# A change to a kernel

A Trainium2 kernel in Tile. Each change is traced through the code before it is run; then its result is given, and at the end why.

## The inputs

The reference program's inputs, by name, type and shape:

~~~text
L0_attn_a_x: float32 [4, 1024, 128]
L0_attn_a_Wk: float32 [128, 128]
L0_attn_a_Wq: float32 [128, 128]
L0_attn_a_Wv: float32 [128, 128]
L0_attn_a_Wo: float32 [128, 128]
L0_attn_a_bo: float32 [128]
L0_attn_a_kln_w: float32 [8]
L0_attn_a_kln_b: float32 [8]
L0_attn_a_qln_w: float32 [8]
L0_attn_a_qln_b: float32 [8]
L0_attn_b_ternary_factor_u: float32 [1024, 128]
L0_attn_b_ternary_factor_v: float32 [1024, 128]
L0_ffn_ln1_g: float32 [128]
L0_ffn_ln1_b: float32 [128]
L0_ffn_attn_w: float32 [128, 128]
L0_ffn_ln2_g: float32 [128]
L0_ffn_ln2_b: float32 [128]
L0_ffn_gate_w: float32 [8, 128]
L0_ffn_gate_proj: float32 [8, 512, 128]
L0_ffn_up_proj: float32 [8, 512, 128]
L0_ffn_down_proj: float32 [8, 128, 512]
~~~

## The kernel

This version passes the check below. Parts that the changes do not touch are left out, as marked.

~~~python
import math
from contextlib import ExitStack
import concourse.bass as bass
import concourse.tile as tile
from concourse import mybir
from concourse._compat import with_exitstack
from concourse.masks import make_identity
F32 = mybir.dt.float32
F32R = mybir.dt.float32r
BF16 = mybir.dt.bfloat16
I32 = mybir.dt.int32
U32 = mybir.dt.uint32
AF = mybir.ActivationFunctionType
ALU = mybir.AluOpType
AX = mybir.AxisListType
PSUM = bass.MemoryType.PSUM
DRAM = bass.MemoryType.DRAM
P = 128
EPS = 1e-5
MASKED = -1e30
B, T, E = 4, 1024, 128
NT = T // P
H, D = 16, 8
HS = 4
HP = 32
C, R = 16, 64
NPAIR = C // 2
SCALE = 0.03125
NE, INTER = 8, 512
NFC = INTER // P
TOP = 2
GB = 2
GT = GB * NT
SLOTS = GT * TOP + NE - 1
CH = 512
TC = CH // P
HL = 4
LATE = 5
class Plan:
    def __init__(self):
        self.events, self.streams = [], []
    def spread(self, start, end, costs, steps):
        if isinstance(costs, int):
            costs = [1] * costs
        self.streams.append(steps)
        done, pace = 0, (end - start) / sum(costs)
        for c in costs:
            self.events.append((start + (done + c / 2) * pace, len(self.events), steps))
            done += c
    def at(self, time, what):
        def once():
            yield what
        self.spread(time, time, 1, once())
    def run(self):
        for _, _, steps in sorted(self.events, key=lambda e: e[:2]):
            next(steps)()
        for steps in self.streams:
            assert next(steps, None) is None
@with_exitstack
def kernel_body(
    ctx: ExitStack,
    tc: tile.TileContext,
    x: bass.AP,
    wq: bass.AP,
# ... lines 65 to 86 left out
):
    nc = tc.nc
    plan = Plan()
    const = ctx.enter_context(tc.tile_pool(name="const", bufs=1))
    ps_m = ctx.enter_context(tc.tile_pool(name="ps_m", bufs=1, space=PSUM))
    xs = const.tile([P, B * NT, E], F32, name="xs")
    xv = x.rearrange("b (t p) e -> p b t e", p=P)
    ov = out.rearrange("b (t p) e -> p b t e", p=P)
    for lo in range(0, NT, TC):
        nc.sync.dma_start(out=xs[:, lo : lo + TC, :], in_=xv[:, 0, lo : lo + TC])
    wqkv = const.tile([P, 3, E], F32, name="wqkv")
    for n, w in enumerate((wq, wk, wv)):
        nc.scalar.dma_start(out=wqkv[:, n, :], in_=w)
    hw_in = const.tile([P, 2, D], F32, name="hw_in")
    hb_in = const.tile([P, 2, D], F32, name="hb_in")
# ... lines 102 to 107 left out
    wo_sb = const.tile([P, E], F32, name="wo_sb")
    nc.sync.dma_start(out=wo_sb, in_=wo)
    bo_sb = const.tile([P, E], F32, name="bo_sb")
    nc.sync.dma_start(out=bo_sb, in_=bo.partition_broadcast(P))
    lnp = const.tile([P, 4], F32, name="lnp")
    for n, v in enumerate((ln1_g, ln1_b, ln2_g, ln2_b)):
        nc.sync.dma_start(out=lnp[:, n : n + 1], in_=v.unsqueeze(1))
    aw_sb = const.tile([P, E], F32, name="aw_sb")
    nc.sync.dma_start(out=aw_sb, in_=attn_wT)
    gw_sb = const.tile([P, NE], F32, name="gw_sb")
    nc.sync.dma_start(out=gw_sb, in_=gate_wT)
    ident = const.tile([P, P], F32, name="ident")
    make_identity(nc, ident)
    ident_r = const.tile([P, P], F32R, name="ident_r")
    nc.vector.tensor_copy(ident_r, ident)
    ident16 = const.tile([P, P], BF16, name="ident16")
    nc.vector.tensor_copy(ident16, ident)
    mask16 = const.tile([P, P], BF16, name="mask16")
    nc.gpsimd.memset(mask16, 0.0)
    nc.gpsimd.affine_select(
        out=mask16,
        in_=mask16,
# ... lines 130 to 135 left out
    rank = const.tile([P, NE], F32, name="rank")
    ones16 = const.tile([P, P], BF16, name="ones16")
    above = const.tile([P, P], BF16, name="above")
    steps_1 = const.tile([P, P], F32, name="steps_1")
    steps_p = const.tile([P, SLOTS + 1], F32, name="steps_p")
    lane = const.tile([P, 1], F32, name="lane")
    tile_of = const.tile([P, GT * TOP], F32, name="tile_of")
    base_e = const.tile([P, TC], F32, name="base_e")
    neg_half = const.tile([P, 1], F32, name="neg_half")
    nc.gpsimd.memset(neg_half, -0.5)
    def constants():
        nc.gpsimd.memset(base_e, math.e)
        nc.gpsimd.memset(ones16, 1.0)
        nc.gpsimd.affine_select(
            out=above,
            in_=ones16,
# ... lines 152 to 163 left out
        ):
            nc.gpsimd.iota(
                dst,
                pattern=pattern,
                base=base,
                channel_multiplier=channel,
                allow_small_or_imprecise_dtypes=True,
            )
    def pools_from(*specs):
        stack = ExitStack()
        got = [
            stack.enter_context(
                tc.tile_pool(name=n, bufs=bufs, space=space, side=side, reuse_waits="tile")
                if space is not None
                else tc.tile_pool(name=n, bufs=bufs, side=side, reuse_waits="tile")
            )
            for n, bufs, space, side in specs
        ]
        return got, stack.close
    def split(hi, lo, src):
        nc.vector.tensor_copy(hi, src)
        nc.vector.tensor_tensor(lo, src, hi.bitcast(F32), ALU.subtract)
    def inv_std(dst, var):
        nc.vector.tensor_scalar_add(dst, var, EPS)
        half = neg_half
        for k in range(1, len(dst.shape) - 1):
            half = half.unsqueeze(k)
        nc.gpsimd.tensor_tensor(dst, dst, half.to_broadcast(list(dst.shape)), ALU.pow)
    def layer_norm(dst, src, apply=None):
        n = src.shape[1]
        st = ln.tile([P, NT, 6], F32, name="ln_st")
        mv = ln.tile([P, NT, 2], F32, name="ln_mv")
        rs = ln.tile([P, NT], F32, name="ln_rs")
# ... lines 197 to 201 left out
        for t in range(n):
            (apply or nc.vector).tensor_scalar(
# ... lines 204 to 206 left out
                rs[:, t : t + 1],
                op0=ALU.subtract,
                op1=ALU.mult,
            )
    def turned(src, half, evacuate, pool=None):
        first = src(half * TC)
        r = first.dtype == F32R
        ps = (pool or ps_m).tile([P, CH], first.dtype, name="ps_tr", tag="misc")
        for k in range(TC):
            t = src(half * TC + k)
            nc.tensor.transpose(ps[:, k * P : (k + 1) * P], t, ident_r if r else ident)
        evacuate(slice(half * CH, (half + 1) * CH), ps.bitcast(F32) if r else ps)
    HALVES = range(NT // TC)
    ln = ctx.enter_context(tc.tile_pool(name="ln", bufs=2))
    def attention():
        units = [(b, s) for b in range(B) for s in range(H // HS)]
        end = len(units)
        (one, two, exps), close_main = pools_from(
            ("a_one", 1, None, "left"), ("a_two", 2, None, "left"), ("a_exp", 4, None, "left")
        )
# ... lines 227 to 232 left out
        hw = one.tile([P, 2, H, D], F32, name="hw")
        hb = one.tile([P, 2, H, D], F32, name="hb")
# ... lines 235 to 237 left out
        for n in range(2):
            w = wqkv[:, n, :].rearrange("p (h d) -> p h d", d=D)
            mean = one.tile([P, H], F32, name="w_mean")
            nc.vector.tensor_reduce(mean, w, AX.X, ALU.add)
            nc.vector.tensor_scalar_mul(mean, mean, 1.0 / D)
            nc.vector.tensor_tensor(w, w, mean.unsqueeze(2).to_broadcast([P, H, D]), ALU.subtract)
        qps = [r_one.tile([P, NT, HS, HP], F32R, name=f"pad_q{n}") for n in range(2)]
        kps = [r_one.tile([P, NT, HS, HP], F32R, name=f"pad_k{n}") for n in range(2)]
        vps = [one.tile([P, NT, HS, HP], F32, name=f"pad_v{n}") for n in range(2)]
        kzs = [
            [p.tile([P, T], F32R, name=f"kz{n}{g}") for g in range(HS)]
            for n, p in enumerate((r_one, one))
        ]
        for n in range(2):
            for t in (kps[n], qps[n], *kzs[n]):
                nc.vector.memset(t.bitcast(F32), 0.0)
            nc.vector.memset(vps[n], 0.0)
            nc.gpsimd.memset(kps[n][:, :, :, 3 * D : 3 * D + 2].bitcast(F32), 1.0)
            nc.gpsimd.memset(vps[n][:, :, :, D : D + 1], 1.0)
        qkvs, outs, sets = {}, {}, {}
        def project(b):
            qkv = qkvs[b] = r_two.tile([P, NT, 3 * E], F32, name="qkv")
            def norm(half):
                lo = b * NT + half * TC
                layer_norm(xn, xs[:, lo : lo + TC, :], nc.gpsimd if b else None)
            def product(t):
                ps = ps_m.tile([P, CH], F32, name="ps_qkv", tag="misc")
                nc.tensor.matmul(
                    ps[:, : 3 * E],
                    nT[:, t % TC * P : (t % TC + 1) * P],
                    wqkv.rearrange("p n e -> p (n e)"),
                    start=True,
                    stop=True,
                )
                nc.scalar.copy(qkv[:, t, :], ps[:, : 3 * E])
                sq = r_two.tile([P, 2 * H, D], F32, name="h_sq")
                nc.scalar.activation(sq, ps[:, : 2 * E].rearrange("p (g d) -> p g d", d=D), AF.Square)
                nc.vector.tensor_reduce(rs[:, t], sq, AX.X, ALU.add)
            def root():
                nc.vector.tensor_scalar(rs, rs, 1.0 / D, EPS, op0=ALU.mult, op1=ALU.add)
                nc.vector.reciprocal(rs, rs)
                nc.scalar.activation(rs, rs, AF.Sqrt)
            def heads(lo, n):
                g = 2 * H
                flat = qkv[:, lo : lo + n, : 2 * E]
                qk = flat.rearrange("p t (g d) -> p t g d", d=D)
                eng = nc.gpsimd if b else nc.vector
                nc.vector.tensor_tensor(
                    qk, qk, rs[:, lo : lo + n].unsqueeze(3).to_broadcast([P, n, g, D]), ALU.mult
                )
                for w, op in ((hw, ALU.mult), (hb, ALU.add)):
                    w = w.rearrange("p n h d -> p (n h d)").unsqueeze(1)
                    eng.tensor_tensor(flat, flat, w.to_broadcast([P, n, 2 * E]), op)
            rs = r_one.tile([P, NT, 2 * H], F32, name="h_rs")
            for half in HALVES:
                xn = r_two.tile([P, TC, E], F32, name="xn")
                nT = r_two.tile([P, CH], F32, name="nT")
                yield lambda: norm(half)
                yield lambda: turned(
                    lambda t: xn[:, t % TC, :],
                    half,
                    lambda c, ps: nc.scalar.copy(nT, ps),
                )
                for t in range(half * TC, (half + 1) * TC):
                    yield lambda: product(t)
            yield root
            for lo in range(0, NT, 2):
                yield lambda: heads(lo, 2)
        def own(n, which):
            b, s = units[n]
            c0 = which * E + s * HS * D
            return qkvs[b][:, :, c0 : c0 + HS * D].rearrange("p t (g d) -> p t g d", d=D)
        def fill(n):
            qp, kp = qps[n % 2], kps[n % 2]
            def block(pad, k):
                return pad[:, :, :, k * D : (k + 1) * D]
            split(block(kp, 0), block(kp, 1), own(n, 1))
            nc.gpsimd.tensor_copy(block(kp, 2), block(kp, 0).bitcast(F32))
            split(block(qp, 0), block(qp, 2), own(n, 0))
            nc.gpsimd.tensor_copy(block(qp, 1), block(qp, 0).bitcast(F32))
            nc.gpsimd.memset(qp[:, :, :, 3 * D : 3 * D + 2].bitcast(F32), 0.0)
        def fill_values(n):
            nc.gpsimd.tensor_copy(vps[n % 2][:, :, :, :D], own(n, 2))
        def head_set(n):
            kz, qp, kp = kzs[n % 2], qps[n % 2], kps[n % 2]
            kT = r_one.tile([P, T], F32R, name="kT")
            qT = r_one.tile([P, T], F32R, name="qT")
            qmT = two.tile([P, T], F32R, name="qmT")
            mx = two.tile([P, NT, HS, 2], F32, name="mx")
            neg = two.tile([P, NT, HS], F32, name="neg")
            sets[n] = (kz, qmT)
            def turn(pad, half, evacuate):
                turned(lambda t: pad[:, t].rearrange("p g d -> p (g d)"), half, evacuate)
            def apart(half, g):
                r, c = slice(g * HP, (g + 1) * HP), slice(half * CH, (half + 1) * CH)
                nc.scalar.copy(kz[g][r, c], kT[r, c].bitcast(F32))
            def maxima(i, pair, c0, cw, diagonal):
                for g in (2 * pair, 2 * pair + 1):
                    ps = ps_mx.tile([P, CH], F32, name="ps_max")
                    nc.tensor.matmul(
                        ps[:, :cw],
                        qT[:, i * P : (i + 1) * P],
                        kz[g][:, c0 : c0 + cw],
                        start=True,
                        stop=not diagonal,
                    )
                    if diagonal:
                        nc.tensor.matmul(ps[:, cw - P : cw], ident16, mask16, start=False, stop=True)
                    nc.vector.tensor_reduce(
                        mx[:, i, g : g + 1, c0 // CH], ps[:, :cw].unsqueeze(1), AX.X, ALU.max
                    )
            def finish(half):
                tiles = slice(half * TC, (half + 1) * TC)
                m = mx[:, tiles, :, 0]
                if half:
                    nc.vector.tensor_tensor(m, m, mx[:, tiles, :, 1], ALU.max)
                nc.vector.tensor_scalar_mul(neg[:, tiles], m, -1.0)
                split(qp[:, tiles, :, 3 * D], qp[:, tiles, :, 3 * D + 1], neg[:, tiles])
            for half in HALVES:
                yield lambda: turn(kp, half, lambda c, ps: nc.scalar.copy(kT[:, c], ps))
                yield lambda: turn(qp, half, lambda c, ps: nc.scalar.copy(qT[:, c], ps))
            for half in HALVES:
                for g in range(HS):
                    yield lambda: apart(half, g)
            for half in HALVES:
                for i in range(half * TC, (half + 1) * TC):
                    w = (i + 1) * P
# ... lines 365 to 368 left out
                yield lambda: finish(half)
                yield lambda: turn(qp, half, lambda c, ps: nc.vector.tensor_copy(qmT[:, c], ps))
        late, avs = [], {}
        def weigh(n):
            b, s = units[n]
            if s == 0:
                outs[b] = two.tile([P, NT, E], F32, name="o_tok")
            def scores(c, j, pair):
# ... lines 377 to 379 left out
                ex = exps.tile([P, 2, CH], F32, name="ex")
                for i in range(2):
                    ps = ps_sc.tile([P, CH], F32, name="ps_s")
                    nc.tensor.matmul(
                        ps[:, off:],
                        kz[2 * pair + i][:, j * P : (j + 1) * P],
                        qmT[:, c * CH + off : (c + 1) * CH],
                        start=True,
                        stop=not diagonal,
                    )
                    if diagonal:
                        nc.tensor.matmul(
                            ps[:, off : off + P], mask16, ident16, start=False, stop=True
                        )
                    nc.scalar.activation(ex[:, i, off:], ps[:, off:], AF.Exp)
                late.append((n, c, j, pair, off, ex))
                if pair and len(late) > 3:
                    values()
            for c in HALVES:
                for j in range(TC * (c + 1)):
                    for pair in range(2):
                        yield lambda: scores(c, j, pair)
        def values():
            pairs = [late.pop(0) for _ in range(2)]
            n, c, j, _, off, _ = pairs[0]
            if (n, c) not in avs:
                avs[n, c] = ps_av.tile([P, CH], F32, name="ps_av")
# ... lines 407 to 416 left out
        def divide(n, c):
            b, s = units[n]
            av = two.tile([P, CH], F32, name="av_sb")
            nc.scalar.copy(av, avs.pop((n, c)))
            def scaled(_, ps):
                pv = ps.rearrange("p (t g d) -> p t g d", t=TC, d=HP)
                rc = two.tile([P, TC, HS], F32, name="rc")
                nc.vector.reciprocal(rc, pv[:, :, :, D])
                nc.vector.tensor_tensor(
                    outs[b][:, c * TC : (c + 1) * TC, s * HS * D : (s + 1) * HS * D].rearrange(
                        "p t (g d) -> p t g d", d=D
                    ),
                    pv[:, :, :, :D],
                    rc.unsqueeze(3).to_broadcast([P, TC, HS, D]),
                    ALU.mult,
                )
            turned(lambda t: av[:, t * P : (t + 1) * P], 0, scaled)
        def project_out(b):
            oT = one.tile([P, T], F32, name="oT")
            def product(half):
                ps = ps_m.tile([P, TC, E], F32, name="ps_y", tag="misc")
                for k in range(TC):
                    t = half * TC + k
                    nc.tensor.matmul(
                        ps[:, k, :], oT[:, t * P : (t + 1) * P], wo_sb, start=True, stop=True
                    )
                y = two.tile([P, TC, E], F32, name="y")
                nc.vector.tensor_tensor(
                    y, ps, bo_sb.unsqueeze(1).to_broadcast([P, TC, E]), ALU.add
                )
                t0 = b * NT + half * TC
                xt = xs[:, t0 : t0 + TC, :]
                nc.gpsimd.tensor_tensor(xt, xt, y, ALU.add)
            for half in HALVES:
                yield lambda: turned(
                    lambda t: outs[b][:, t, :], half, lambda c, ps: nc.scalar.copy(oT[:, c], ps)
                )
                yield lambda: product(half)
        set_costs = [300] * 4 + [100] * 8
        for i in range(NT):
            widths = [min(CH, (i + 1) * P - c0) for c0 in range(0, (i + 1) * P, CH)]
            set_costs += [w + 80 for w in widths for _ in range(2)]
            set_costs += [400] * 2 if i % TC == TC - 1 else []
        weigh_costs = [
            CH - max(0, j * P - c * CH) + 60
            for c in HALVES
            for j in range(TC * (c + 1))
            for _ in range(2)
        ]
        for b in range(B):
            plan.spread(4 * b - 3.9, 4 * b - 1.9, 17, project(b))
            plan.spread(4 * b + 4.1, 4 * b + 4.3, 4, project_out(b))
        for n in range(end):
            plan.at(n - 1.3, lambda n=n: fill(n))
            plan.at(n - 0.9, lambda n=n: fill_values(n))
            plan.spread(n - 0.98, n - 0.1, set_costs, head_set(n))
            plan.spread(n, n + 1, weigh_costs, weigh(n))
        plan.at(end - 1 + 0.001, close_prep)
        def rest():
            while late:
                values()
        plan.at(end + 0.05, rest)
        plan.at(end + 0.35, lambda: (close_ps(), close_main()))
    mo = ctx.enter_context(tc.tile_pool(name="mo", bufs=1))
    mo2 = ctx.enter_context(tc.tile_pool(name="mo2", bufs=2))
    mo4 = ctx.enter_context(tc.tile_pool(name="mo4", bufs=4))
    dram = ctx.enter_context(tc.tile_pool(name="dram", bufs=2, space=DRAM))
    def experts(start, ready, opens, side, last):
        groups, held = {}, {}
        def group(g):
            if g not in groups:
                groups[g] = dict(
                    tokens=dram.tile([GT * P, E], F32, name="tokens"),
                    outs=dram.tile([SLOTS * P, E], F32, name="outs"),
                    chosen=mo2.tile([P, GT, TOP, NE], BF16, name="chosen"),
                    shares=mo2.tile([P, GT, TOP], F32, name="shares"),
                    slot=mo2.tile([P, GT * TOP], U32, name="slot"),
                    token=mo2.tile([P, SLOTS], U32, name="token"),
                    expert=mo2.tile([1, SLOTS], I32, name="expert"),
                )
            return groups[g]
        def load():
            (w,), held["close_lo"] = pools_from(("m_lo", 1, None, side))
            w_lo = held["lo"] = w.tile([P, NE, 2, INTER], F32R, name="w_lo")
            def one(e):
                for k, src in enumerate((gate_projT, up_projT)):
                    nc.sync.dma_start(out=w_lo[:, e, k, :].bitcast(F32), in_=src[:, e])
            for e in range(NE):
                yield lambda: one(e)
        def halve():
            (w,), held["close_hi"] = pools_from(("m_hi", 1, None, side))
            w_hi = held["hi"] = w.tile([P, NE, 2, INTER], F32R, name="w_hi")
            w_lo = held["lo"]
            def one(e):
                raw = w_lo[:, e].bitcast(F32)
                nc.scalar.copy(w_hi[:, e], raw)
                nc.vector.tensor_tensor(w_lo[:, e], raw, w_hi[:, e].bitcast(F32), ALU.subtract)
            for e in range(NE):
                yield lambda: one(e)
        def open_feed():
            (wdp, two), close = pools_from(("m_wd", 1, None, side), ("m_2", 2, None, side))
            (ps_gu, ps_1), close_ps = pools_from(
                ("m_gu", 2, PSUM, "left"), ("m_ps", 1, PSUM, "left")
            )
            wd = wdp.tile([P, NE, NFC, E], F32, name="wd")
            nc.sync.dma_start(out=wd, in_=down_projT)
            held.update(wd=wd, two=two, ps_gu=ps_gu, ps_1=ps_1)
            held["close_feed"] = lambda: (
                close_ps(),
# ... lines 526 to 529 left out
        def route(b, half):
# ... lines 531 to 534 left out
            h = mo.tile([P, TC, E], F32, name="h", tag="w0")
            nrm = mo.tile([P, TC, E], F32, name="nrm", tag="w1")
            l1T = mo.tile([P, CH], F32, name="l1T", tag="w2")
            tT = mo.tile([P, CH], F32, name="tT", tag="w3")
            def turn(dst, n):
                turned(
                    lambda t: nrm[:, t, :],
                    0,
                    lambda c, ps: nc.scalar.activation(
                        dst,
                        ps,
                        AF.Identity,
                        scale=lnp[:, n : n + 1],
                        bias=lnp[:, n + 1 : n + 2],
                    ),
                )
            def mix():
                ps = ps_m.tile([P, TC, E], F32, name="ps_mix", tag="misc")
                for k in range(TC):
                    nc.tensor.matmul(
                        ps[:, k, :], l1T[:, k * P : (k + 1) * P], aw_sb, start=True, stop=True
                    )
                nc.vector.tensor_tensor(h, h, ps, ALU.add)
                nc.gpsimd.tensor_tensor(xb, xb, h, ALU.add)
            def second():
                layer_norm(nrm, h)
                nc.scalar.dma_start(
                    out=gr["tokens"].rearrange("(t p) e -> p t e", p=P)[:, tiles, :], in_=nrm
                )
            def choose():
                ps = ps_m.tile([P, TC, NE], F32, name="ps_lg", tag="misc")
                for t in range(TC):
                    nc.tensor.matmul(
                        ps[:, t, :], tT[:, t * P : (t + 1) * P], gw_sb, start=True, stop=True
                    )
                lg = mo.tile([P, TC, NE], F32, name="lg")
# ... lines 571 to 573 left out
                def top(n):
                    m = mo.tile([P, TC], F32, name=f"top_m{n}")
                    r = mo.tile([P, TC], F32, name="top_r")
                    o = mo.tile(full, F32, name="top_o")
                    nc.vector.tensor_reduce(m, lg, AX.X, ALU.max)
                    nc.vector.tensor_tensor(o, lg, m.unsqueeze(2).to_broadcast(full), ALU.is_equal)
                    nc.vector.tensor_tensor(o, o, rb, ALU.mult)
                    nc.vector.tensor_reduce(r, o, AX.X, ALU.max)
                    c = gr["chosen"][:, tiles, n, :]
                    nc.vector.tensor_tensor(c, rb, r.unsqueeze(2).to_broadcast(full), ALU.is_equal)
                    return m, c
                m1, o1 = top(0)
                nc.vector.scalar_tensor_tensor(lg, o1, MASKED, lg, op0=ALU.mult, op1=ALU.add)
                m2, _ = top(1)
                nc.vector.tensor_tensor(m2, m2, m1, ALU.subtract)
                nc.gpsimd.tensor_tensor(m2, base_e, m2, ALU.pow)
                nc.vector.tensor_scalar_add(m1, m2, 1.0)
                w = gr["shares"][:, tiles]
# ... lines 592 to 594 left out
            yield lambda: layer_norm(nrm, h)
            yield lambda: turn(l1T, 0)
            yield mix
            yield second
            yield lambda: turn(tT, 2)
            yield choose
        def place(g):
# ... lines 602 to 605 left out
            pos = mo.tile([P, n], F32, name="pos")
            table = mo.tile([P, 2, SLOTS], F32, name="table")
            def sums():
                at = mo.tile([P, n, NE], F32, name="at", tag="w0")
                ps = ps_m.tile([P, 2, n, NE], F32, name="ps_pl", tag="misc")
                for k, m in enumerate((above, ones16)):
                    nc.tensor.matmul(
                        ps[:, k].rearrange("p n e -> p (n e)"), m, flat, start=True, stop=True
                    )
                tot = mo.tile([P, n, NE], F32, name="pl_tot", tag="w1")
                run = [mo.tile([P, n, NE], F32, name=f"pl_run{k}", tag=f"w{k + 2}") for k in range(2)]
# ... lines 617 to 624 left out
                tiles = mo.tile([P, NE], F32, name="pl_tiles")
                more = mo.tile([P, NE, GT], F32, name="pl_more")
# ... lines 627 to 634 left out
                ends = [mo.tile([P, NE], F32, name=f"pl_end{k}") for k in range(2)]
# ... lines 636 to 641 left out
                base = mo.tile([P, NE], F32, name="pl_base")
                nc.vector.tensor_tensor(base, end, tiles, ALU.subtract)
                nc.vector.tensor_scalar_mul(base, base, float(P))
                nc.vector.tensor_tensor(at, at, have, ALU.add)
                nc.vector.tensor_tensor(at, at, tot, ALU.subtract)
                nc.vector.tensor_tensor(
                    at, at, base.unsqueeze(1).to_broadcast([P, n, NE]), ALU.add
# ... lines 649 to 651 left out
                nc.vector.tensor_copy(gr["slot"], pos)
                full = [1, SLOTS, NE]
                past = mo.tile(full, F32, name="pl_past", tag="w2")
                which = mo.tile([1, SLOTS], F32, name="pl_which")
# ... lines 656 to 664 left out
            def rows(lo, m):
                cols = slice(lo, lo + m)
                full = [P, m, SLOTS + 1]
                ge = mo.tile(full, F32, name="pl_ge", tag="w0")
                row = mo.tile([P, m], F32, name="pl_row")
                oh_p = mo.tile([P, m, P], BF16, name="oh_p", tag="w1")
                oh_t = mo.tile([P, m, 2, SLOTS], BF16, name="oh_t", tag="w2")
# ... lines 672 to 681 left out
                hot = oh_t[:, :, 1, :]
                nc.vector.tensor_tensor(hot, ge[:, :, :SLOTS], ge[:, :, 1:], ALU.subtract)
                nc.vector.tensor_tensor(
                    oh_t[:, :, 0, :],
# ... lines 686 to 697 left out
                ps = ps_m.tile([P, 2, SLOTS], F32, name="ps_tb", tag="misc")
# ... lines 699 to 706 left out
                if lo:
                    nc.vector.tensor_tensor(table, table, ps, ALU.add)
                else:
                    nc.vector.tensor_copy(table, ps)
                if lo + m == n:
# ... lines 712 to 719 left out
        def feed(g):
            gr = group(g)
            got, xT, hid, hT = {}, {}, {}, {}
            def gather(j):
                got[j] = mo4.tile([P, E], F32, name="got", tag="row")
                nc.gpsimd.indirect_dma_start(
                    out=got[j],
                    out_offset=None,
                    in_=gr["tokens"],
                    in_offset=bass.IndirectOffsetOnAxis(ap=gr["token"][:, j : j + 1], axis=0),
                )
            def enter(j):
                two = held["two"]
                ps = held["ps_1"].tile([P, P], F32, name="ps_xT")
                nc.tensor.transpose(ps, got.pop(j), ident)
                xa = two.tile([P, P], F32, name="xa")
                hi = two.tile([P, P], F32R, name="x_hi")
                lo = two.tile([P, P], F32R, name="x_lo")
                nc.vector.tensor_scalar(
                    xa, ps, lnp[:, 2:3], lnp[:, 3:4], op0=ALU.mult, op1=ALU.add
                )
                split(hi, lo, xa)
                xT[j] = (hi, lo)
            def hidden(j):
                two, w_hi, w_lo = held["two"], held["hi"], held["lo"]
                hi, lo = xT.pop(j)
                e = nc.tensor.value_load(gr["expert"][:, j : j + 1], min_val=0, max_val=NE - 1)
                ps = held["ps_gu"].tile([P, 2, INTER], F32, name="ps_gu")
                for x, w, n in ((hi, w_hi, 0), (hi, w_lo, 1), (lo, w_hi, 2)):
                    for k in range(2):
                        nc.tensor.matmul(
# ... lines 751 to 756 left out
                sg = two.tile([P, INTER], F32, name="sg")
                nc.scalar.activation(sg, ps[:, 0, :], AF.Silu)
                h = two.tile([P, INTER], F32, name="hid")
                nc.vector.tensor_tensor(h, sg, ps[:, 1, :], ALU.mult)
                hid[j] = (e, h)
            def turn(j):
                e, h = hid.pop(j)
                ps = held["ps_1"].tile([P, NFC, P], F32, name="ps_hT")
                for f in range(NFC):
                    nc.tensor.transpose(ps[:, f, :], h[:, f * P : (f + 1) * P], ident)
                t = held["two"].tile([P, NFC, P], F32, name="hT")
                nc.scalar.copy(t, ps)
                hT[j] = (e, t)
            def down(j):
                e, t = hT.pop(j)
                ps = held["ps_1"].tile([P, E], F32, name="ps_dn")
# ... lines 773 to 780 left out
                y = held["two"].tile([P, E], F32, name="y")
                nc.vector.tensor_copy(y, ps)
                nc.sync.dma_start(out=gr["outs"][j * P : (j + 1) * P, :], in_=y)
            stages = ((gather, 0), (enter, 3), (hidden, 4), (turn, 5), (down, 6))
            def step(k):
                for what, delay in stages:
                    if 0 <= k - delay < SLOTS:
                        what(k - delay)
            for k in range(SLOTS + 6):
                yield lambda: step(k)
        def merge(g):
            gr = group(g)
            def add(t):
                for k in range(TOP):
                    c = t * TOP + k
                    y = mo4.tile([P, E], F32, name="back", tag="row")
                    nc.gpsimd.indirect_dma_start(
                        out=y,
                        out_offset=None,
# ... lines 800 to 810 left out
                        in_=xs[:, lo : lo + TC, :],
                    )
            for t in range(GT):
                yield lambda: add(t)
        def routes(b, begin, length):
            for half in HALVES:
                at = begin + half * length / 2
                plan.spread(at, at + length / 2, 7, route(b, half))
        for b in range(B - 1):
            routes(b, ready(b), 2.4)
        plan.spread(ready(1) + 2.5, ready(1) + 3.6, 5, place(0))
        for at, n, steps in opens:
            plan.spread(*at, n, {"load": load, "halve": halve}[steps]())
        plan.at(start + 0.36, open_feed)
        begin = start + 0.1
        plan.spread(begin, begin + 4.4, SLOTS + 6, feed(0))
        routes(B - 1, start + 0.6, 1.4)
        plan.spread(start + 2, start + 3.4, 5, place(1))
        plan.spread(start + 4.1, start + 8.5, SLOTS + 6, feed(1))
        plan.spread(start + 5.2, start + 8.4, GT, merge(0))
        plan.at(start + 8.6, lambda: held["close_feed"]())
        plan.spread(start + 8.7, start + 8.7 + (0.1 if last else 1.3), GT, merge(1))
    def channels(start):
        units = [(b, pr) for b in range(B) for pr in range(NPAIR)]
        end = start + len(units)
        pools, closers, held, made, facs, zTs, gTs = {}, {}, {}, {}, {}, [], {}
        late, acc = [], {}
        def opened(what, *specs):
            got, closers[what] = pools_from(*specs)
            return got
        def open_prep():
            pools["z"], pools["hl"] = opened(
                "prep", ("c_z", 1, None, "left"), ("c_hl", 2, None, "left")
            )
            zTs[:] = [pools["z"].tile([P, T], F32R, name=f"z_{n}") for n in ("hi", "lo")]
        def open_main():
            pools["one"], pools["two"], pools["three"] = opened(
                "main",
                ("c_one", 1, None, "right"),
                ("c_two", 2, None, "right"),
                ("c_three", 3, None, "right"),
            )
            pools["l_two"], pools["l_three"] = opened(
                "mid", ("c_l2", 2, None, "left"), ("c_l3", 3, None, "left")
            )
            pools["f"], pools["v"], pools["q"], pools["p"] = opened(
                "ps",
                ("c_f", 3, PSUM, "left"),
                ("c_v", 2, PSUM, "left"),
                ("c_q", 1, PSUM, "left"),
                ("c_p", 1, PSUM, "left"),
            )
        def normalise(b):
            hi, lo = zTs
            for half in HALVES:
                qz = pools["hl"].tile([P, TC, E], F32, name="qz", bufs=1)
                lo_t = b * NT + half * TC
                yield lambda: layer_norm(qz, xs[:, lo_t : lo_t + TC, :])
                yield lambda: turned(
                    lambda t: qz[:, t % TC, :], half, lambda c, ps: split(hi[:, c], lo[:, c], ps)
                )
        def factor(m, kind):
            cols = slice(units[m][1] * P, (units[m][1] + 1) * P)
            pool = pools["hl"] if kind == 0 else pools["two"]
            raw = pool.tile([P, 2, P], F32, name=f"f_raw{kind}", bufs=1)
            hi = pool.tile([P, 2, P], F32R, name=f"f_hi{kind}", bufs=kind + 1)
            lo = pool.tile([P, 2, P], F32R, name=f"f_lo{kind}", bufs=kind + 1)
            for w, f in enumerate(((fac_uT, fac_vT), (fac_u, fac_v))[kind]):
                nc.sync.dma_start(out=raw[:, w, :], in_=f[cols, :] if kind else f[:, cols])
            nc.vector.tensor_scalar_mul(raw, raw, SCALE)
            split(hi, lo, raw)
            facs[m, kind] = (hi, lo)
        def factors(m):
            two, three = pools["l_two"], pools["l_three"]
            ua = [two.tile([P, T], F32R, name=f"ua{i}") for i in range(2)]
            tk_u = pools["three"].tile([P, NT, 2, R], F32, name="tk_u")
            vs = {}
            made[m] = (ua, tk_u, vs)
            hls = {}
            def open_half(half):
                vs[half] = (
                    [three.tile([P, CH], F32R, name=f"vh{i}") for i in range(2)],
                    [three.tile([P, CH], F32R, name=f"vl{i}") for i in range(2)],
                    three.tile([P, TC, 2, R], F32, name="tk_v"),
                )
            def product(t):
                if t % TC == 0:
                    open_half(t // TC)
                zh, zl = zTs
                ps = pools["p"].tile([P, 4, R], F32, name="ps_pr", tag="misc")
                cols = slice(t * P, (t + 1) * P)
                o = ps.rearrange("p g r -> p (g r)")
                fh, fl = (f.rearrange("p w r -> p (w r)") for f in facs[m, 0])
                nc.tensor.matmul(o, zh[:, cols], fh, start=True, stop=False)
                nc.tensor.matmul(o, zh[:, cols], fl, start=False, stop=False)
                nc.tensor.matmul(o, zl[:, cols], fh, start=False, stop=True)
                hl = hls[t] = pools["hl"].tile([P, 4, 2, R], F32R, name="hl", bufs=HL)
                nc.scalar.copy(tk_u[:, t], ps[:, :2])
                nc.scalar.copy(vs[t // TC][2][:, t % TC], ps[:, 2:])
                split(hl[:, :, 0, :], hl[:, :, 1, :], ps)
            def turn(half, g):
                i = g % 2
                def evacuate(cols, ps):
                    if g < 2:
                        nc.scalar.copy(ua[i][:, cols], ps)
                    else:
                        vh, vl, _ = vs[half]
                        for r in (slice(0, R), slice(R, P)):
                            nc.vector.tensor_copy(vh[i][r], ps[:R])
                            nc.scalar.copy(vl[i][r], ps[R:])
                turned(
                    lambda t: hls[t][:, g].rearrange("p h r -> p (h r)"),
                    half,
                    evacuate,
                    ps_m if g % 2 else pools["p"],
                )
            for half in HALVES:
                for t in range(half * TC, (half + 1) * TC):
                    yield lambda: product(t)
                for g in range(4):
                    yield lambda: turn(half, g)
        def gates(m):
            b, pr = units[m]
            ua, _, vs = made[m]
            def step(j, c):
                vh, vl, _ = vs[j // TC]
                q, i = divmod(j, 2)
                cols = slice(c * CH, (c + 1) * CH)
                rows = slice(j % TC * P, (j % TC + 1) * P)
                qh = pools["l_three"].tile([P, 2, CH], F32, name="qh")
                for ch in range(2):
                    ps = pools["f"].tile([P, CH], F32, name="ps_f")
                    nc.tensor.matmul(ps, vh[ch][:, rows], ua[ch][:, cols], start=True, stop=False)
                    nc.tensor.matmul(ps, vl[ch][:, rows], ua[ch][:, cols], start=False, stop=True)
                    nc.scalar.activation(qh[:, ch, :], ps, AF.Sigmoid)
                if (i, c) == (0, 0):
                    held[m, q] = pools["two"].tile([P, 4, 2, 2 * TC, 2, HP], F32, name="blocks")
                to = held[m, q][:, :, c, :, i, :].rearrange("p a n l -> p n a l")
                nc.vector.transpose(to, qh.rearrange("p h (k a l) -> p (h k) a l", a=4, l=HP))
                late.append((m, j, c, qh))
                if len(late) > 1:
                    sums()
                if (i, c) == (1, 1):
                    shuffle(m, q)
            for j in range(NT):
                for c in HALVES:
                    yield lambda: step(j, c)
        def shuffle(m, q):
            src = held.pop((m, q)).rearrange("p a c n i l -> p a (c n i l)")
            dst = pools["two"].tile([P, 4, 2, 2 * TC, 2, HP], F32, name="turned")
            d = dst.rearrange("p a c n i l -> p a (c n i l)")
            for r in range(4):
                for a in range(4):
                    to = (a + r) % 4
                    nc.sync.dma_start(
                        out=d[to * HP : (to + 1) * HP, a, :],
                        in_=src[a * HP : (a + 1) * HP, to, :],
                    )
            held[m, q] = dst
        def sums():
            m, j, c, qh = late.pop(0)
            if c not in acc:
                acc[c] = pools["v"].tile([P, CH], F32, name="ps_v")
            for ch in reversed(range(2)):
                nc.tensor.matmul(
                    acc[c][ch * R : (ch + 1) * R, :],
                    made[m][2][j // TC][2][:, j % TC, ch, :],
                    qh[:, ch, :],
                    start=j == 0,
# ... lines 980 to 983 left out
        def turned_sums(m, q):
            tk_u = made[m][1]
            def step(j):
                g = held[m, q]
                if j == 0:
                    if q % 2 == 0:
                        held[m, "v"] = pools["q"].tile([P, 2, CH // 2], F32, name="ps_q")
                ps = held[m, "v"][:, q % 2]
                c, k = divmod(j, TC)
                for ch in reversed(range(2)):
                    nc.tensor.matmul(
                        ps[ch * R : (ch + 1) * R, :],
                        tk_u[:, j, ch, :],
                        g[:, :, c, ch * TC + k].rearrange("p a i l -> p i a l"),
                        start=j == 0,
                        stop=j == NT - 1,
                    )
                if j == NT - 1:
                    del held[m, q]
                    if q % 2:
                        back(m, 1, q // 2, held.pop((m, "v")).rearrange("p n s -> p (n s)"))
            for j in range(NT):
                yield lambda: step(j)
        def back(m, w, c, ps_v):
            b, pr = units[m]
            v = pools["one"].tile([P, CH], F32, name="vT")
            hi = pools["one"].tile([P, CH], F32R, name="vT_hi")
            lo = pools["one"].tile([P, CH], F32R, name="vT_lo")
            nc.scalar.copy(v, ps_v)
            split(hi, lo, v)
            ps = ps_m.tile([P, CH], F32, name="ps_g", tag="misc")
            fh, fl = (f[:, w, :] for f in facs[m, 1])
            nc.tensor.matmul(ps, fh, hi, start=True, stop=False)
            nc.tensor.matmul(ps, fl, hi, start=False, stop=False)
            nc.tensor.matmul(ps, fh, lo, start=False, stop=True)
            if pr == 0 and w == 0:
                if c == 0:
                    gTs[b] = pools["one"].tile([P, T], F32, name="gT")
                nc.vector.tensor_copy(gTs[b][:, c * CH : (c + 1) * CH], ps)
            else:
                g = gTs[b][:, c * CH : (c + 1) * CH]
                nc.vector.tensor_tensor(g, g, ps, ALU.add)
        def finish(b):
            for half in HALVES:
                t0 = b * NT + half * TC
                xt = xs[:, t0 : t0 + TC, :]
                yield lambda: turned(
                    lambda t: gTs[b][:, t * P : (t + 1) * P],
                    half,
                    lambda c, ps: nc.vector.tensor_tensor(
                        xt, xt, ps.rearrange("p (t e) -> p t e", e=E), ALU.add
                    ),
                )
        plan.at(start - 2.5, open_prep)
        plan.at(start - 1.3, open_main)
        for b in range(B):
            t = start + b * NPAIR
            if b:
                plan.spread(t - 0.98, t - 0.92, 4, normalise(b))
            else:
                plan.spread(t - 2.2, t - 1.8, 4, normalise(b))
            plan.spread(t + NPAIR + 0.75, t + NPAIR + 0.8, 2, finish(b))
        for m in range(len(units)):
            t = start + m
            plan.at(t - 1.25 if m else t - 1.29, lambda m=m: factor(m, 0))
            plan.at(t + 0.1, lambda m=m: factor(m, 1))
            plan.spread(t - 0.9, t - 0.02, 16, factors(m))
            plan.spread(t, t + 1, 16, gates(m))
            for q in range(4):
                at = t + (4 * (q + 1) + LATE) / 16
                plan.spread(at, at + 0.25, 8, turned_sums(m, q))
        def rest():
            while late:
                sums()
        plan.at(end + 0.02, rest)
        plan.at(end + 0.03, lambda: (closers["mid"](), closers["prep"]()))
        plan.at(end + 0.85, lambda: (closers["ps"](), closers["main"]()))
    plan.at(-3.95, constants)
    attention()
    experts(
        16,
        lambda b: 4.4 + 4 * b,
        (((15.02, 15.4), NE, "load"), ((15.4, 16.02), NE, "halve")),
        "right",
        False,
    )
    channels(26)
    experts(
        59,
        lambda b: 26 + 8 * (b + 1) + 0.85,
        (((58.04, 58.1), NE, "load"), ((58.5, 58.8), NE, "halve")),
        "left",
        True,
    )
    plan.run()
# ... lines 1079 to 1097 left out
        "ln1_g": i[f + "ln1_g"],
        "ln1_b": i[f + "ln1_b"],
        "attn_wT": i[f + "attn_w"].T,
        "ln2_g": i[f + "ln2_g"],
        "ln2_b": i[f + "ln2_b"],
        "gate_wT": i[f + "gate_w"].T,
        "gate_projT": i[f + "gate_proj"].transpose(2, 0, 1),
        "up_projT": i[f + "up_proj"].transpose(2, 0, 1),
        "down_projT": down.transpose(3, 0, 2, 1),
    }
def kernel(**inputs):
    import numpy as _np
    import concourse.bacc as _bacc
    from concourse.bass_utils import run_bass_kernel_spmd as _run
    nc = _bacc.Bacc("TRN2", target_bir_lowering=False, num_devices=1)
    arrays, args = {}, []
    for name, a in _layouts({k: _np.asarray(v) for k, v in inputs.items()}).items():
        a = _np.ascontiguousarray(a)
        arrays[f"in_{name}_dram"] = a
        args.append(
            nc.dram_tensor(
                f"in_{name}_dram", a.shape, mybir.dt.from_np(a.dtype), kind="ExternalInput"
            ).ap()
        )
    args.append(nc.dram_tensor("out_0_dram", (B, T, E), F32, kind="ExternalOutput").ap())
    with tile.TileContext(nc, schedule_with_timeline_sim=True) as tc:
        kernel_body(tc, *args)
    r = _run(nc, [arrays], core_ids=[0])
    return r.results[0]["out_0_dram"]
~~~

## The check

Each version is built for the chip and then run in the instruction-level simulator with its race detector on. The run must end, and the outputs must be finite and agree with the reference within bounds. A version can fail by a data race, a semaphore race, a deadlock, NaN or inf, wrong values, a read of memory that it has not written, or a refusal by the build. The simulator fills memory that was never written with NaN and refuses most reads of bytes that still belong to an earlier tile. Tile gives a tile its slot at its first write; tiles of one tag take their slots in the order in which the code first writes them, while other ready work may be reordered; a deadlock over slots is found when the kernel is built.

## Change 1, to the kernel above

~~~diff
--- before.py
+++ after.py
@@ -1120,7 +1120,7 @@
             ).ap()
         )
     args.append(nc.dram_tensor("out_0_dram", (B, T, E), F32, kind="ExternalOutput").ap())
-    with tile.TileContext(nc, schedule_with_timeline_sim=True) as tc:
+    with tile.TileContext(nc, linearize=True) as tc:
         kernel_body(tc, *args)
     r = _run(nc, [arrays], core_ids=[0])
     return r.results[0]["out_0_dram"]
~~~

### Trace

1. The diff has one hunk. `tile.TileContext(nc, schedule_with_timeline_sim=True)` becomes `tile.TileContext(nc, linearize=True)`. No buffer, bank, tag, shape or index in `kernel_body` is altered. What moves is the order in which the builder places instructions and gives slots to tiles: no longer a simulated timeline but, by the flag's name, the order in which the code emits them.

2. That order comes from `Plan.run`, which sorts by `e[:2]`, time and then insertion number, and calls `next(steps)()`. Data dependencies already agree with emission order, so the values computed are unchanged. The question is slots: in a strict order, a tile's first write needs a slot whose previous tile has all its accessors earlier in that order. Each rotating tag must therefore fit its `bufs` in plan order.

3. Attention, `ex`, `bufs` 4. `late.append` runs per pair, and `if pair and len(late) > 3: values()` pops two. Counts run 1, 2, 3, 4 and then 2, later 3, 4, 2. At most four tiles are live, so this tag fits.

4. Experts, tag "row", `mo4`. At step k `gather(k)` precedes `enter(k - 3)`, so tiles k-3 to k are live: four, then three after the pop. `merge` adds two `back` tiles between steps at each `add`, one after the other; the end of `add` is left out. `xT` has `enter(k - 3)` before `hidden(k - 4)`: two live against two buffers. `hid` and `hT` likewise hold two.

5. Channels, `hl` with `bufs=HL`, 4. Products of half 0 make four tiles, the four turns read them, and only then does product 4 come. It fits. `f_hi0` has one buffer: `factor(m, 0)` is at t-1.25, while the previous unit's products end before t-1.02. Does that overlap? The previous unit's `factors` run from t-1.9 to t-1.02; products are indices 0-3 and 8-11 of 16, so the last is at t-1.9+11.5×0.055 = t-1.2675, just before t-1.25. It closes.

6. `vh`, `vl` and `tk_v` have three buffers. Unit m+1 opens half 1 at t+0.1+8.5×0.055 = t+0.5675. The last sum over half 0 of m (j=3, c=1, k=7) is popped at gates step 8, t+8.5/16 = t+0.531. This one fits as well.

7. `turned` in `shuffle`: `pools["two"].tile(..., name="turned")`, with `("c_two", 2, None, "right")`, so two slots. Gates step k=2j+c is at t+(k+0.5)/16. `shuffle(m, q)` runs at `(i, c) == (1, 1)`, k=4q+3, hence sixteenth 4q+3.5. `turned_sums` starts at `(4 * (q + 1) + LATE) / 16` = sixteenth 4q+9 and spreads eight steps over four sixteenths: 4q+9.25, 4q+9.75, and so on to 4q+12.75.

8. First trip: `turned` 0 is written at 3.5 and read from 9.25 to 12.75. `turned` 1 is written at 7.5 and read from 13.25 to 16.75. `turned` 2 is first written at 11.5. Both slots are then taken: tile 0 still has the matmuls of j=5 (11.75), j=6 (12.25) and j=7 (12.75) ahead of it in plan order. Middle trip: tile 3 is written at 15.5, while tile 1 is read until 16.75. The last q of a unit meets the same with the next unit: q=0 of m+1 at 19.5, tile 2 read until 20.75.

9. Could the first write of tile 2 slip past those matmuls? A reordering scheduler can hold the `nc.sync.dma_start(out=d[...])` while ready matmuls go ahead, which is how the earlier version lives with `LATE = 5`. In linear order the DMA must be placed before j=5 to 7. It needs tile 0's slot, and tile 0's release depends on those later matmuls. The cycle does not depend on timing.

10. `blocks` in the same pool is made at k=4q and last read at k=4q+3, so it is not a second fault. `ps_q`, one buffer: q=0 and q=1 share a tile until 16.75, and the next is made at 17.25. It fits.

11. Linear order keeps dependencies, so races and wrong values have no source here. The ranked fault is the third `turned` tile against two slots, certain on a linear order and met in the build. The remaining doubt is how strictly the flag binds the order, which no printed line defines. The forecast is a deadlock over slots.

Verdict before the run: it deadlocks (chance of passing: 8 in 100).

### Result

The version deadlocked.

~~~text
DeadlockException: Deadlock detected!
Tile turned_14666 (needed by I-14667, InstDMACopy from kernel.py::965) is waiting for a slot of tag 'turned' (without tag= or offset=, a tile's tag is its name) of pool 'c_two' (bufs=2); all of that tag's slots are held by turned_14443, turned_14548.
If the tiles on a line above must be live at the same time, raise bufs= for their tag or give some of them another tag.
  line 1123, in kernel: with tile.TileContext(nc, linearize=True) as tc:
~~~

## Trying a fix

Step 8 found it: turned_14666 is the third `turned`, due at sixteenth 11.5; turned_14443 and turned_14548 are the first two, filling `bufs=2` of 'c_two'. The tag needs three slots. Lowering `LATE` below 3.75 would run `back(m, 1, 0)` before `gTs[b]` exists at 15.5.

~~~diff
--- before.py
+++ after.py
@@ -945,5 +945,7 @@
                     nc.scalar.activation(qh[:, ch, :], ps, AF.Sigmoid)
                 if (i, c) == (0, 0):
-                    held[m, q] = pools["two"].tile([P, 4, 2, 2 * TC, 2, HP], F32, name="blocks")
+                    held[m, q] = pools["two"].tile(
+                        [P, 4, 2, 2 * TC, 2, HP], F32, name="blocks", bufs=1
+                    )
                 to = held[m, q][:, :, c, :, i, :].rearrange("p a n l -> p n a l")
                 nc.vector.transpose(to, qh.rearrange("p h (k a l) -> p (h k) a l", a=4, l=HP))
@@ -958,5 +960,5 @@
         def shuffle(m, q):
             src = held.pop((m, q)).rearrange("p a c n i l -> p a (c n i l)")
-            dst = pools["two"].tile([P, 4, 2, 2 * TC, 2, HP], F32, name="turned")
+            dst = pools["two"].tile([P, 4, 2, 2 * TC, 2, HP], F32, name="turned", bufs=3)
             d = dst.rearrange("p a c n i l -> p a (c n i l)")
             for r in range(4):
~~~

With three slots, `turned` 3 comes at 15.5, after tile 0's last read at 12.75, and this holds across units. Each such tile takes 16 KiB per partition and SBUF is nearly full, so `blocks` drops to one buffer: its last read, in `shuffle` at k=4q+3, precedes the next at k=4q+4. The pool's total is unchanged. A later slot conflict, in the rest of `channels` or the second `experts`, remains the main risk, but the counted tags fit. Chance of passing: 87 in 100.

The patched version passed the check.

The run confirms that three `turned` slots and one `blocks` slot suffice in linear order, and that no second deadlock was hidden; nothing was run on a chip. The patch cures the fault and keeps `linearize=True`. It gives up the second `blocks` buffer: the next q's transposes must wait for the `shuffle` DMAs. That `gTs[b]` exists "at 15.5" guesses at lines 980 to 983. The need to shrink `blocks` was not tested alone.

## Why change 1 failed

The rule comes from the message: a tile whose tag has every slot held waits, and a wait that cannot end is a deadlock. With `linearize=True` the DMA that first writes the tile must precede the very matmuls that would free its slot. The original kernel has the same lines and was protected by `schedule_with_timeline_sim=True`, under which ready matmuls can go ahead of a waiting DMA.

On a chip. The build stops while the instructions are being ordered, so no program exists and nothing reaches a chip.

The trace in hindsight. The forecast before the run was right, and by the reported cause. Steps 7 to 9 decided it, and they hold on a recount, as do step 5's t-1.2675 against t-1.25 and step 6's t+0.531 against t+0.5675. Steps 1, 2 and 9 rested on the flag's name; the result settles step 11's doubt about how strictly it binds the order. Step 4 rested partly on `add`, which is left out. The trace named no second fault, and the patched version, which changes only the buffer counts of `turned` and `blocks`, met none. Step 10's reading of `blocks` is borne out: one buffer passed.

To carry over. When a change fixes the instruction order to the emission order, check for each rotating tag whether its next first write is emitted while all of that tag's slots are held by tiles whose last read or write comes later; tags that relied on reordering then deadlock.
